# A change to a kernel

A Trainium2 kernel in raw Bass. Each change is traced through the code before it is run; then its result is given, and at the end why.

## The inputs

From the reference program:

~~~python
kernel_name = 'mk_adj_preln_d1_adj_r2_c952da'
_drawn_inputs = setup_inputs
def setup_inputs(seed: int=0):
    np.random.seed(seed)
    _w = jnp.asarray
    def _rec_inputs():
        import jax
        import jax.numpy as jnp
        _gk = jax.random.key(seed)
        x = -0.0001538 + 1 * jax.random.normal(jax.random.fold_in(_gk, 1), (128, 128, 384), jnp.float32)
        _a = jax.random.bernoulli(jax.random.fold_in(_gk, 2), 0.03125, (128, 128, 128))
        _a = jnp.logical_or(_a, jnp.swapaxes(_a, -1, -2))
        _a = jnp.logical_or(_a, jnp.eye(128, dtype=bool))
        _af = _a.astype(jnp.float32)
        _af = _af * jax.random.uniform(jax.random.fold_in(_gk, 3), (128, 128, 128), jnp.float32, 0.05, 0.999992)
        adj = _af
        return (x, adj)
    x, adj = _rec_inputs()
    def _L0_gnn_setup():
        import jax, jax.numpy as jnp
        import numpy as np
        B, N, D, H = (8, 512, 384, 12)
        HD = D // H
        def _split_heads(x):
            b, n, _ = x.shape
            return x.reshape(b, n, H, HD).transpose(0, 2, 1, 3)
        key = jax.random.key(seed)
        ks = jax.random.split(key, 10)
        input_graph = jax.random.normal(ks[0], (B, N, D), dtype=jnp.float32)
        u = jax.random.uniform(ks[1], (B, N, N), dtype=jnp.float32)
        keep = jax.random.uniform(ks[2], (B, N, N)) < 0.15
        adj = jnp.where(keep, u, 0.0)
        s = 1.0 / np.sqrt(D)
        Wq = jax.random.normal(ks[3], (D, D), dtype=jnp.float32) * s
        bq = jnp.zeros((D,), dtype=jnp.float32)
        Wk = jax.random.normal(ks[4], (D, D), dtype=jnp.float32) * s
        bk = jnp.zeros((D,), dtype=jnp.float32)
        Wv = jax.random.normal(ks[5], (D, D), dtype=jnp.float32) * s
        bv = jnp.zeros((D,), dtype=jnp.float32)
        beta = jnp.asarray(0.1, dtype=jnp.float32)
        return {'input_graph': input_graph, 'adj': adj, 'Wq': Wq, 'bq': bq, 'Wk': Wk, 'bk': bk, 'Wv': Wv, 'bv': bv, 'beta': beta}
    _L0_gnn_all = _L0_gnn_setup()
    _L0_gnn_in = {k: v for k, v in _L0_gnn_all.items() if k in ('Wq', 'bq', 'Wk', 'bk', 'Wv', 'bv', 'beta')}
    del _L0_gnn_all
    return {'x': x, 'adj': adj, 'L0_gnn_Wq': _L0_gnn_in['Wq'], 'L0_gnn_bq': _L0_gnn_in['bq'], 'L0_gnn_Wk': _L0_gnn_in['Wk'], 'L0_gnn_bk': _L0_gnn_in['bk'], 'L0_gnn_Wv': _L0_gnn_in['Wv'], 'L0_gnn_bv': _L0_gnn_in['bv'], 'L0_gnn_beta': _L0_gnn_in['beta']}
def setup_inputs(seed=0):
    import zlib
    import numpy as np
    out = dict(_drawn_inputs(seed))
    spreads = {'L0_gnn_bq': (0.0, 0.744), 'L0_gnn_bk': (0.0, 0.8), 'L0_gnn_bv': (0.0, 0.1)}
    factors = {}
    for name, (base, spread) in spreads.items():
        noise = np.random.default_rng([zlib.crc32(name.encode()), seed]).standard_normal(out[name].shape)
        drawn = base * np.exp(spread * noise) if base else spread * noise
        out[name] = jnp.asarray(drawn.astype(out[name].dtype))
    for name, factor in factors.items():
        out[name] = (out[name] * factor).astype(out[name].dtype)
    return out
~~~

## The kernel

This version passes the check below. Parts that the changes do not touch are left out, as marked.

~~~python
from contextlib import ExitStack
import concourse.bass as bass
from concourse import mybir
F32 = mybir.dt.float32
F32R = mybir.dt.float32r
BF16 = mybir.dt.bfloat16
FP16 = mybir.dt.float16
I32 = mybir.dt.int32
ALU = mybir.AluOpType
ACT = mybir.ActivationFunctionType
AX = mybir.AxisListType
HEADS = 12
# ... lines 13 to 15 left out
SHRINK = 4.0
BINADE = 1 << 23
def graph_attention_kernel(nc, x, adj, wq, bq, wk, bk, wv, bv, beta, out):
    GRAPHS, N, D = x.shape
    P = 128
    HD = D // HEADS
    HPC = P // HD
    CH = D // P
    G = 4
    STEPS = GRAPHS // G
    TOK = G * N
    SLOTS = G * CH
    CHUNKS = STEPS * SLOTS
    LAG = 0
    SCALE = float(HD) ** -0.5
    VW = HD + 1
    BLOCKS = {"q": (0, 1, 0), "k": (0, 0, 1)}
    STACK = 3 * HD
    assert N == P and TOK == 512 and HPC * N == 512
    UNITS = ([("q", c) for c in range(CH)] + [("k", c) for c in range(CH)] + [("v", j) for j in range(G)])
    NB = len(UNITS)
    QK = 2 * CH
    PARTS = ((0, 0), (1, 0), (0, 1))
    MMS = CH * len(PARTS)
    ATOMS = []
    for o, (kind, n) in enumerate(UNITS):
        ATOMS += [(o, m, D if kind == "v" else TOK) for m in range(MMS)]
# ... lines 43 to 52 left out
    PB = 3
    def bank_of(s, o):
        return (NB * s + o) % PB
    LAST = STEPS - 1
# ... lines 57 to 61 left out
    last_atoms = [(o, m, D if kind == "v" else HALF * N) for o, (kind, n) in enumerate(LAST_UNITS) for m in range(MMS)]
# ... lines 63 to 71 left out
    def units_of(s):
        return LAST_UNITS if s == LAST else UNITS
    def tokens_of(s, o):
        if s < LAST:
            return 0, G
        return (0, HALF) if o < QK + HALF else (HALF, G)
    def turn_of(s, o):
        return o if s < LAST or o < QK else o - HALF
    def pieces_of(s, u):
        if s < LAST:
            return s, PIECES[u]
        slot = SLOTS * (s - LAST) + u
        return LAST, LAST_PIECES[slot] if slot < LAST_SLOTS else []
# ... lines 85 to 98 left out
    with ExitStack() as ctx:
        def sb(name, shape, dt):
            return ctx.enter_context(nc.sbuf_tensor(name, shape, dt))
        def sem(name):
            return ctx.enter_context(nc.semaphore(name))
# ... lines 104 to 109 left out
        gap = sb("gap", [P, 2, D], I32)
        gap_row = sb("gap_row", [1, 2, D], F32)
        b_col = sb("b_col", [P, 2, CH], F32)
        bias_qk = sb("bias_qk", [P, 2, CH], F32)
        v_bound = sb("v_bound", [P, HEADS], F32)
        v_scale = sb("v_scale", [P, HEADS], F32)
        bv_row = sb("bv_row", [P, D], F32)
        beta_col = sb("beta_col", [P, 1], F32)
        half = sb("half", [P, G], F32)
        xs = sb("xs", [P, XB, G, D], F32)
        adjs = sb("adjs", [P, G, N], F32)
        mask = sb("mask", [P, 2, G, N], F32)
        weighted = sb("weighted", [P, G, N], F32)
        xb = sb("xb", [P, 2, G, D], F32)
# ... lines 124 to 129 left out
        hn = sb("hn", [P, G, D], F32)
        h_parts = sb("h_parts", [P, G, 2, D], FP16)
        hT = sb("hT", [P, 2, G, 2, CH, N], FP16)
        qT = sb("qT", [P, 2, CH, TOK], FP16)
        kT = sb("kT", [P, 2, CH, TOK], FP16)
        q_st = sb("q_st", [P, 2, HPC, CH, TOK], FP16)
        k_st = sb("k_st", [P, 2, HPC, CH, TOK], FP16)
        w_raw = (k_st[:].rearrange("p a i c t -> p (a i c t)").bitcast(F32)[:, HPC * CH * TOK - CH * 3 * D:]
                 .rearrange("p (c n) -> p c n", c=CH))
        w_sq = (q_st[:].rearrange("p a i c t -> p (a i c t)").bitcast(BF16)[:, 2 * HPC * CH * TOK - CH * 3 * D:]
                .rearrange("p (n c d) -> p n c d", n=3, c=CH))
        v_f = sb("v_f", [P, 2, D], F32)
        v1 = sb("v1", [P, 2, G, HEADS, VW], FP16)
        v2 = sb("v2", [P, 2, G, HEADS, HD], FP16)
        biased = sb("biased", [P, 2, HPC, N], F32)
        neg_max = sb("neg_max", [P, 2, HPC], F32)
        probs = sb("probs", [P, 2, HPC, N], F32)
        pT = sb("pT", [P, 2, 2, HPC, N], FP16)
        inv_sum = sb("inv_sum", [P, 2, HEADS], F32)
        on = sb("on", [P, 2, D], F32)
        ps_s = ctx.enter_context(nc.psum_tensor("ps_s", [P, 512], F32))
        ps_t = [ctx.enter_context(nc.psum_tensor(f"ps_t{b}", [P, 512], F32)) for b in range(2)]
        ps_p = [ctx.enter_context(nc.psum_tensor(f"ps_p{b}", [P, 512], F32)) for b in range(PB)]
# ... lines 153 to 158 stand in the diff
        beta_in = sem("beta_in")
        x_in = [sem(f"x_in{b}") for b in range(XB)]
        adj_in = sem("adj_in")
        q_in = [sem(f"q_in{c}") for c in range(CH)]
        k_in = [sem(f"k_in{c}") for c in range(CH)]
        stored = [sem(f"stored{b}") for b in range(2)]
# ... lines 165 to 174 left out
        b_turned = sem("b_turned")
        bias_set = sem("bias_set")
        wq_scaled = sem("wq_scaled")
        wk_scaled = sem("wk_scaled")
# ... lines 179 to 185 stand in the diff
        rstd_done = sem("rstd_done")
        shift_done = sem("shift_done")
        normed = sem("normed")
        mask_parts = sem("mask_parts")
        mask_done = sem("mask_done")
        xb_done = sem("xb_done")
        h_turned = sem("h_turned")
        first_high = sem("first_high")
        first_low = sem("first_low")
        h_high = sem("h_high")
        h_low = sem("h_low")
        hT_in = sem("hT_in")
# ... lines 198 to 206 left out
        turned = sem("turned")
        p_high_done = sem("p_high_done")
        p_low_done = sem("p_low_done")
        pv_done = sem("pv_done")
# ... lines 211 to 216 stand in the diff
        def run_steps(step):
            for s in range(STEPS + 1):
                step(s, s % 2)
        def chunk(s, par, u, behind):
# ... lines 221 to 226 left out
        def rows_of(row):
            return row.rearrange("(o d) -> o d", o=1).broadcast_to([P, D])
        W_COLS = [slice(n * D, (n + 1) * D) for n in range(3)]
        def heads_first(row):
            return row.rearrange("p (i e) -> p e i", i=HPC)
        def dims_first(row):
            return row.rearrange("p (e i) -> p e i", i=HPC)
        block = ctx.enter_context(nc.Block())
        @block.sync
        def _(sp):
            sp.dma_start(xs[:, 0, 0:G // 2], x_v[0][:, 0:G // 2]).then_inc(x_in[0], 16)
            for n, src in ((1, wk), (0, wq)):
                sp.dma_start(w_raw[:, :, W_COLS[n]], src.rearrange("(c p) n -> p c n", p=P)).then_inc(w_in[n], 16)
            sp.dma_start(xs[:, 1], x_v[1]).then_inc(x_in[1], 16)
            sp.dma_start(w_raw[:, :, W_COLS[2]], wv.rearrange("(c p) n -> p c n", p=P)).then_inc(w_in[2], 16)
            sp.dma_start(bv_row[:], rows_of(bv)).then_inc(bv_in, 16)
            sp.dma_start(beta_col[:], beta.broadcast_to([P, 1])).then_inc(beta_in, 16)
            sp.dma_start(adjs[:], adj_v[0]).then_inc(adj_in, 16)
            for s in range(2, XB - 1):
                sp.dma_start(xs[:, s], x_v[s]).then_inc(x_in[s], 16)
            def spread(s, par, kind, c, half=0):
                n, src, dst, landed = (0, qT, q_st, q_in) if kind == "q" else (1, kT, k_st, k_in)
                wait(sp, scores_done, SLOTS * (s - 1))
                sp.nop(nofuse=True)
                sp.wait_ge(qk_low, QK * (s + half) + CH * n + c + 1)
                sp.nop(nofuse=True)
                t = slice(HALF * N * half, HALF * N * (half + 1)) if s == LAST else slice(0, TOK)
# ... lines 254 to 276 stand in the diff
                sp.nop(nofuse=True)
                sp.dma_start(adjs[:], adj_v[1]).then_inc(adj_in, 16)
            def last_steps(s, par):
                if s == LAST:
# ... lines 281 to 299 left out
            def step(s, par):
# ... lines 301 to 303 left out
                if s >= LAST:
                    last_steps(s, par)
                    return
                proj, attend = 0 <= s <= STEPS - 1, 1 <= s <= STEPS
                if 2 <= s <= STEPS:
                    store(s - 2, 2)
                ahead = s + XB - 1
                if ahead < STEPS:
                    wait(sp, xb_done, G * s)
# ... lines 313 to 335 stand in the diff
                    sp.nop(nofuse=True)
                    sp.dma_start(adjs[:], adj_v[s + 1]).then_inc(adj_in, 16)
                if attend:
                    store(s - 1, 1)
            run_steps(step)
            for b in range(2):
                sp.wait_ge(stored[b], 16 * GRAPHS // 2)
        @block.gpsimd
        def _(pool):
# ... lines 345 to 349 left out
            pool.memset(half[:], -0.5).then_inc(consts_set, 1)
            pool.wait_ge(consts_set, 3)
            def rstd_of(s, par):
                wait(pool, var_done, G * (s + 1))
                wait(pool, normed, G * s)
                pool.nop(nofuse=True)
                pool.tensor_scalar(var_eps[:], mean_var[:, par, :, 1], SHRINK * SHRINK, SHRINK * SHRINK * EPS, ALU.mult,
                                   ALU.add).then_inc(eps_added, 1)
                pool.tensor_scalar(neg_mean[:], mean_var[:, par, :, 0], -1.0, None, ALU.mult).then_inc(eps_added, 1)
                pool.wait_ge(eps_added, 2 * (s + 1))
                pool.tensor_tensor(rstd[:], var_eps[:], half[:], ALU.pow).then_inc(rstd_done, 1)
                pool.wait_ge(rstd_done, s + 1)
# ... lines 362 to 372 stand in the diff
                wait(pool, biased_done, HPC * SLOTS * (s - 1))
                pool.nop(nofuse=True)
                wait(pool, mask_done, s)
                pool.tensor_scalar(mask[:, par], adjs[:], 0.0, MASKED, ALU.is_le, ALU.mult).then_inc(mask_parts, 1)
            def weighted_of(s, par):
                wait(pool, mask_done, s)
                pool.tensor_scalar(weighted[:], adjs[:], beta_col[:, 0:1], None, ALU.mult).then_inc(mask_parts, 1)
            def mask_of(s, par):
                pool.wait_ge(mask_parts, 2 * s)
                pool.tensor_tensor(mask[:, par], mask[:, par], weighted[:], ALU.add).then_inc(mask_done, 1)
            def add_bias(s, par, j):
                pool.wait_ge(x_in[s % XB], x_landed(s))
                wait(pool, added, G * (s - 2) + j + 1)
                pool.tensor_tensor(xb[:, par, j, :], xs[:, s % XB, j, :], bv_row[:], ALU.add).then_inc(xb_done, 1)
            def split_v(s, par, j):
                wait(pool, pv_done, SLOTS * (s - 2) + CH * (j + 1))
                pool.wait_ge(v_copied, G * s + j + 1)
                pool.nop(nofuse=True)
                v32 = v_f[:, j % 2].rearrange("p (h d) -> p h d", d=HD)
                pool.tensor_copy(v1[:, par, j, :, 0:HD], v32).then_inc(v_high, 1)
                pool.wait_ge(v_high, G * s + j + 1)
                pool.tensor_tensor(v2[:, par, j], v32, v1[:, par, j, :, 0:HD], ALU.subtract).then_inc(v_split, 1)
            def add_x(s, par, j):
                pool.wait_ge(scaled, G * s + j + 1)
                pool.wait_ge(xb_done, G * s + j + 1)
                pool.tensor_tensor(on[:, j % 2, :], on[:, j % 2, :], xb[:, par, j, :], ALU.add).then_inc(added, 1)
            def step(s, par):
                proj, attend = 0 <= s <= STEPS - 1, 1 <= s <= STEPS
                older = 2 <= s <= STEPS
                if 1 <= s <= LAST:
# ... lines 403 to 408 left out
                tokens, masks = 1 <= s <= STEPS - 2, 1 <= s <= STEPS - 1
                if proj:
                    add_bias(s, par, 0)
                if tokens:
                    split_tokens(s + 1, 0)
                if proj:
                    add_bias(s, par, 1)
                if tokens:
                    split_tokens(s + 1, 1)
                if older:
                    add_x(s - 2, par, 3)
                if s == STEPS:
                    for j in range(HALF, G):
                        split_v(LAST, 1 - par, j)
                if masks:
                    masked_of(s, par)
                if tokens:
                    split_tokens(s + 1, 2)
                if proj:
                    add_bias(s, par, 2)
                if attend:
                    add_x(s - 1, 1 - par, 0)
                if masks:
                    weighted_of(s, par)
                if tokens:
                    split_tokens(s + 1, 3)
                if 1 <= s <= STEPS - 3:
                    rstd_of(s + 2, par)
                if proj:
# ... lines 438 to 440 left out
                if attend:
                    add_x(s - 1, 1 - par, 1)
                if 1 <= s <= STEPS - 1:
                    split_v(s, par, 0)
                    split_v(s, par, 1)
                if 1 <= s < LAST:
# ... lines 447 to 463 stand in the diff
                    pool.tensor_copy(v1[:, par, j, :, HD], v_scale[:]).then_inc(consts_set, 1)
            pool.wait_ge(bv_in, 16)
            pool.wait_ge(beta_in, 16)
            run_steps(step)
        @block.tensor
        def _(pe):
            def bank_free(s, o):
                if s == 0 and o < PB:
                    pe.wait_ge(first_low, o + 1)
                    return
                before, last = (s, o - PB) if o >= PB else (s - 1, NB + o - PB)
                kind, n = units_of(before)[last]
                if kind == "v":
# ... lines 477 to 484 stand in the diff
            def project(s, par, o, first, end):
                kind, n = units_of(s)[o]
# ... lines 487 to 503 stand in the diff
                        col = (D if kind == "k" else 0) + n * P
                        g, end_g = tokens_of(s, o)
                        dst, stationary = bank[:, 0:(end_g - g) * N], w[:, a, c, col:col + P]
                        moving = hT[:, par, g:end_g, b, c, :]
# ... lines 508 to 510 left out
            def scores(n, g, gp, v, odd):
                j, c = v // CH, v % CH
                if j == 0 or (g == LAST and j == HALF):
                    pe.wait_ge(q_in[c], 16 * 3 * (g + 1 + j // HALF))
                    pe.wait_ge(k_in[c], 16 * 3 * (g + 1 + j // HALF))
                wait(pe, biased_done, HPC * n)
                for i in range(HPC):
                    mm = pe.matmul(ps_s[:, i * N:(i + 1) * N], q_st[0:STACK, gp, i, c, j * N:(j + 1) * N],
                                   k_st[0:STACK, gp, i, c, j * N:(j + 1) * N], start=True, stop=True)
                mm.then_inc(scores_done, 1)
            def turn_probs(n, odd):
                pe.wait_ge(exp_done, HPC * (n + 1))
                wait(pe, p_low_done, n - 1)
                for i in range(HPC):
                    mm = pe.transpose(ps_t[odd][:, i * N:(i + 1) * N], probs[:, odd, i, :], ident[:])
                mm.then_inc(turned, 1)
            def values_of(n, g, gp, v, odd):
                j, c = v // CH, v % CH
                if c == 0:
                    wait(pe, scaled, G * g + j - 1)
                    pe.wait_ge(v_split, G * g + j + 1)
                pe.wait_ge(p_low_done, n + 1)
                for i in range(HPC):
                    h = i * CH + c
                    o = ps_o[j % 2][:, h * VW:(h + 1) * VW]
                    high, low = pT[:, odd, 0, i, :], pT[:, odd, 1, i, :]
                    first, second = v1[:, gp, j, h, :], v2[:, gp, j, h, :]
                    pe.matmul(o, high, first, start=True, stop=False)
                    pe.matmul(o, low, first, start=False, stop=False)
                    mm = pe.matmul(o[:, 0:HD], high, second, start=False, stop=True)
                mm.then_inc(pv_done, 1)
            def sum_squares(n, squared):
                if n < 2:
                    pe.wait_ge(b_ready, 2 * n + 1)
                    pe.matmul(ps_n[n][:, 0:D], ones[0:1, :], b_sq[:, n, :], start=True, stop=False)
                for c in range(CH):
                    pe.wait_ge(w_squared, squared + c + 1)
                    mm = pe.matmul(ps_n[n][:, 0:D], ones[:], w_sq[:, n, c, :], start=n == 2 and c == 0, stop=c == CH - 1)
                mm.then_inc(w_summed, 1)
            def turn_row(bank, row):
                if row is gap_row:
                    pe.wait_ge(gap_copied, 1)
                for n in range(2):
                    for c in range(CH):
                        mm = pe.transpose(bank[:, n * CH + c:n * CH + c + 1], row[:, n, c * P:(c + 1) * P], ident[0:1, 0:1])
                mm.then_inc(b_turned, 1)
            def step(s, par):
                proj = 0 <= s <= STEPS - 1
                for u in range(SLOTS + (LAG + 3 if s == STEPS else 0)):
                    scored, turning, valued = (chunk(s, par, u, behind) for behind in (0, 1, 3))
# ... lines 561 to 563 left out
                    products = [(o, m) for o, first, end in runs for m in range(first, end)]
# ... lines 565 to 568 left out
                    for o, m in products[2:4]:
                        project(of, of % 2, o, m, m + 1)
                    if valued:
# ... lines 572 to 587 stand in the diff
            act.dma_start(xs[:, 0, G // 2:], x_v[0][:, G // 2:]).then_inc(x_in[0], 16)
            for i, row in enumerate((bq, bk)):
                act.dma_start(b_row[:, i, :], row.rearrange("(o d) -> o d", o=1)).then_inc(b_in, 16)
            def exps(n, odd):
                wait(act, turned, n - 1)
                for i in range(HPC):
# ... lines 594 to 613 stand in the diff
                act.wait_ge(proj_done, NB * s + o + 1)
                if kind == "v":
                    wait(act, v_split, G * s + n - 1)
                    act.activation(v_f[:, n % 2, :], bank[:, 0:D], ACT.Copy).then_inc(v_copied, 1)
                    return
                wait(act, (q_in if kind == "q" else k_in)[n], 16 * 3 * s)
                dst, b = (qT, 0) if kind == "q" else (kT, 1)
                g, end_g = tokens_of(s, o)
                act.activation(dst[:, 0, n, g * N:end_g * N], bank[:, 0:(end_g - g) * N], ACT.Identity,
                               bias=bias_qk[:, b, n:n + 1]).then_inc(qk_high, 1)
            def p_high(n, odd):
                act.wait_ge(turned, n + 1)
                wait(act, pv_done, n - 1)
                act.activation(pT[:, odd, 0], ps_t[odd][:].rearrange("p (h q) -> p h q", q=N),
                               ACT.Copy).then_inc(p_high_done, 1)
            def step(s, par):
                proj, ahead = 0 <= s <= STEPS - 1, 0 <= s <= STEPS - 2
                for u in range(SLOTS + (LAG + 1 if s == STEPS else 0)):
                    scored, turning = (chunk(s, par, u, behind) for behind in range(2))
                    if scored:
                        exps(scored[0], (u - LAG) % 2)
                    if turning:
                        p_high(turning[0], (u - LAG - 1) % 2)
# ... lines 637 to 646 stand in the diff
            def square(n):
                act.wait_ge(w_in[n], 16)
                for c in range(CH):
                    act.activation(w_sq[:, n, c], w_raw[:, c, W_COLS[n]], ACT.Square).then_inc(w_squared, 1)
            def weight_high(n, c):
# ... lines 652 to 658 stand in the diff
                act.activation(dims_first(b_pre[:, i, :]), heads_first(b_row[:, i, :]), ACT.Copy, scale=scale).then_inc(b_ready, 1)
            square(1)
            square(0)
            for j in range(G):
                normalise(0, 0, j)
# ... lines 664 to 671 stand in the diff
            act.wait_ge(bias_set, 1)
            run_steps(step)
        @block.vector
        def _(dve):
            def moments(s, j):
                dve.wait_ge(x_in[s % XB], x_landed(s))
                wait(dve, var_done, G * (s - 1) + j + 1)
                dve.bn_stats(stats[:, j, :], xs[:, s % XB, j, :]).then_inc(stats_done, 1)
            def variance(s, par, j):
                wait(dve, rstd_done, s - 1)
# ... lines 682 to 691 stand in the diff
                dve.wait_ge(qk_high, QK * s + turn_of(s, o) + 1)
                dst, b = (qT, 0) if kind == "q" else (kT, 1)
                g, end_g = tokens_of(s, o)
                t = slice(g * N, end_g * N)
                dve.scalar_tensor_tensor(out=dst[:, 1, n, t], in0=bank[:, 0:(end_g - g) * N], scalar=bias_qk[:, b, n:n + 1],
                                         in1=dst[:, 0, n, t], op0=ALU.add, op1=ALU.subtract).then_inc(qk_low, 1)
            def low_parts(s, par, u):
                of, ended = ended_in(s, u)
                for o in ended:
                    if units_of(of)[o][0] in ("q", "k"):
                        low_part(of, of % 2, o)
            def bias_scores(n, g, gp, v, odd):
                dve.wait_ge(scores_done, n + 1)
                wait(dve, exp_done, HPC * (n - 1))
# ... lines 706 to 708 left out
                for i in range(HPC):
                    dve.tensor_tensor_reduce(out=biased[:, odd, i, :], in0=ps_s[:, i * N:(i + 1) * N],
                                             in1=mask[:, gp, v // CH, :], scale=-1.0, scalar=3.0e38, op0=ALU.add,
                                             op1=ALU.min, accum_out=neg_max[:, odd, i:i + 1]).then_inc(biased_done, 1)
            def p_low(n, odd):
                dve.wait_ge(p_high_done, n + 1)
# ... lines 715 to 726 stand in the diff
                return ps_o[j % 2][:, 0:HEADS * VW].rearrange("p (h d) -> p h d", d=VW)
            def invert_sums(g, j):
                dve.wait_ge(pv_done, CH * (G * g + j + 1))
                wait(dve, scaled, G * g + j - 1)
                dve.reciprocal(inv_sum[:, j % 2, :], outputs(j)[:, :, HD]).then_inc(inverted, 1)
            def scale_out(g, j):
                dve.wait_ge(inverted, G * g + j + 1)
                wait(dve, stored[j % 2], 16 * (G // 2 * g + j // 2))
# ... lines 735 to 747 stand in the diff
                dve.tensor_tensor(bias_qk[:].rearrange("p n c -> p (n c)"), ps_s[:, 0:2 * CH],
                                  b_col[:].rearrange("p n c -> p (n c)"), ALU.mult).then_inc(bias_set, 1)
                dve.wait_ge(bias_set, 1)
            def scale_v():
                dve.wait_ge(w_summed, 3)
                dve.tensor_reduce(v_bound[:], ps_n[2][:, 0:D].rearrange("p (h d) -> p h d", d=HD), AX.X,
                                  ALU.max).then_inc(v_scaling, 1)
                v_bits, scale_bits = v_bound[:].bitcast(I32), v_scale[:].bitcast(I32)
# ... lines 756 to 758 left out
                dve.tensor_scalar(v_bits, scale_bits, -1.0, float(147 * BINADE), ALU.mult, ALU.add).then_inc(v_scaling, 1)
# ... lines 760 to 762 left out
                dve.tensor_scalar(v_bits, scale_bits, float(127 * BINADE), None, ALU.add).then_inc(v_scaling, 1)
                dve.wait_ge(v_scaling, 5)
                dve.tensor_scalar(v_scale[:], v_bound[:], 2.0 ** -14, 2.0 ** 15, ALU.max, ALU.min).then_inc(v_scaling, 1)
# ... lines 766 to 773 stand in the diff
                dve.tensor_scalar(mask[:, 0], adjs[:], 0.0, MASKED, ALU.is_le, ALU.mult).then_inc(first_masked, 1)
                dve.wait_ge(first_masked, 1)
                dve.scalar_tensor_tensor(out=mask[:, 0], in0=adjs[:], scalar=beta_col[:, 0:1], in1=mask[:, 0],
                                         op0=ALU.mult, op1=ALU.add).then_inc(mask_done, 1)
# ... lines 778 to 797 stand in the diff
                        moments(t, j)
                    if ended:
# ... lines 800 to 807 stand in the diff
            dve.wait_ge(w_summed, 1)
            dve.tensor_copy(gap[:, 1, :].bitcast(F32), ps_n[1][:, 0:D]).then_inc(qk_scaling, 1)
            dve.wait_ge(w_summed, 2)
            dve.wait_ge(qk_scaling, 1)
            dve.tensor_tensor(gap[:, 0, :], gap[:, 1, :], ps_n[0][:, 0:D].bitcast(I32), ALU.subtract).then_inc(qk_scaling, 1)
            dve.wait_ge(qk_scaling, 2)
            dve.tensor_scalar(gap[:, 1, :], gap[:, 0, :], 2, -BINADE, ALU.arith_shift_right,
                              ALU.bitwise_and).then_inc(qk_scaling, 1)
            dve.wait_ge(qk_scaling, 3)
            dve.tensor_scalar(gap[:, 0, :], gap[:, 1, :], float((127 + 1) * BINADE), None, ALU.add).then_inc(qk_scaling, 1)
# ... lines 818 to 843 stand in the diff
    import numpy as np
    import concourse.bacc as bacc
    from concourse.bass_utils import run_bass_kernel_spmd
    nc = bacc.Bacc("TRN2", target_bir_lowering=False, num_devices=1)
    arrays, args = {}, []
    for name in _INS:
# ... lines 850 to 853 left out
        args.append(nc.dram_tensor(f"in_{name}", a.shape, mybir.dt.from_np(a.dtype), kind="ExternalInput").ap())
    shape = arrays["in_x"].shape
    args.append(nc.dram_tensor("out", shape, F32, kind="ExternalOutput").ap())
    graph_attention_kernel(nc, *args)
    return run_bass_kernel_spmd(nc, [arrays], core_ids=[0]).results[0]["out"]
~~~

## The check

Each version is built for the chip and then run in the instruction-level simulator with its race detector on. The run must end, and the outputs must be finite and agree with the reference within bounds. A version can fail by a data race, a semaphore race, a deadlock, NaN or inf, wrong values, a read of memory that it has not written, or a refusal by the build. The simulator fills memory that was never written with NaN and refuses most reads of bytes that still belong to an earlier tile.

## Change 1, to the kernel above

~~~diff
--- before.py
+++ after.py
@@ -153,6 +153,7 @@
         ps_o = [ctx.enter_context(nc.psum_tensor(f"ps_o{b}", [P, 512], F32)) for b in range(2)]
         ps_n = [ps_o[0], ps_o[1], ps_t[0]]
         ps_h = ps_p
+        ps_next = [ps_o[0], ps_o[1], ps_t[1]]
         w_in = [sem(f"w_in{n}") for n in range(3)]
         b_in = sem("b_in")
         bv_in = sem("bv_in")
@@ -179,7 +180,6 @@
         wv_scaled = sem("wv_scaled")
         w_high = sem("w_high")
         w_low = sem("w_low")
-        wk_low = sem("wk_low")
         stats_done = sem("stats_done")
         var_done = sem("var_done")
         eps_added = sem("eps_added")
@@ -211,6 +211,8 @@
         inverted = sem("inverted")
         scaled = sem("scaled")
         added = sem("added")
+        last_scaled = sem("last_scaled")
+        last_added = sem("last_added")
         def wait(eng, s, value):
             if value > 0:
                 eng.wait_ge(s, value)
@@ -254,23 +256,23 @@
                 for b, part in enumerate(BLOCKS[kind]):
                     sp.dma_start(dst[HD * b:HD * (b + 1), par, :, c, t], src[:, part, c, t]).then_inc(landed[c], 16)
             def store(s, j):
-                wait(sp, added, G * s + j + 1)
+                if s == LAST and j == G - 1:
+                    sp.wait_ge(last_added, CH)
+                else:
+                    sp.wait_ge(added, G * s + j + 1)
                 sp.nop(nofuse=True)
                 sp.dma_start(out_v[s, j], on[:, j % 2, :]).then_inc(stored[j % 2], 16)
-            def turn_tokens(s, par, half):
-                rows = slice(G // 2 * half, G // 2 * (half + 1))
+            def turn_tokens(s, par, j):
                 wait(sp, proj_done, NB * (s - 1))
                 sp.nop(nofuse=True)
-                sp.wait_ge(h_low, G * (s - 1) + G // 2 * (half + 1))
+                sp.wait_ge(h_low, G * (s - 2) + j + 1)
                 sp.nop(nofuse=True)
-                sp.dma_start_transpose(hT[:, par, rows].rearrange("p j a c t -> p (j a c) t"),
-                                       h_parts[:, rows].rearrange("p j a d -> p (j a d)")).then_inc(hT_in, 16)
+                sp.dma_start_transpose(hT[:, par, j].rearrange("p a c t -> p (a c) t"),
+                                       h_parts[:, j].rearrange("p a d -> p (a d)")).then_inc(hT_in, 16)
             def first_step():
                 sp.dma_start(xs[:, XB - 1], x_v[XB - 1]).then_inc(x_in[XB - 1], 16)
                 for c in range(CH):
                     spread(0, 0, "q", c)
-                turn_tokens(1, 1, 0)
-                turn_tokens(1, 1, 1)
                 for c in range(CH):
                     spread(0, 0, "k", c)
                 sp.wait_ge(mask_done, 1)
@@ -313,23 +315,29 @@
                     wait(sp, normed, G * s)
                     sp.nop(nofuse=True)
                     sp.dma_start(xs[:, ahead % XB], x_v[ahead]).then_inc(x_in[ahead % XB], 16)
+                more = 0 <= s <= STEPS - 2
                 if proj:
                     spread(s, par, "q", 0)
+                if more:
+                    turn_tokens(s + 1, 1 - par, 0)
+                if proj:
                     spread(s, par, "q", 1)
                 if 2 <= s <= STEPS:
                     store(s - 2, 3)
-                if 0 <= s <= STEPS - 2:
-                    turn_tokens(s + 1, 1 - par, 0)
+                if more:
+                    turn_tokens(s + 1, 1 - par, 1)
                 if proj:
                     spread(s, par, "q", 2)
+                if more:
+                    turn_tokens(s + 1, 1 - par, 2)
+                if proj:
                     spread(s, par, "k", 0)
                 if attend:
                     store(s - 1, 0)
+                if more:
+                    turn_tokens(s + 1, 1 - par, 3)
                 if proj:
                     spread(s, par, "k", 1)
-                if 0 <= s <= STEPS - 2:
-                    turn_tokens(s + 1, 1 - par, 1)
-                if proj:
                     spread(s, par, "k", 2)
                 if 0 <= s <= STEPS - 2:
                     sp.wait_ge(mask_done, s + 1)
@@ -362,11 +370,11 @@
                 pool.tensor_tensor(shift[:], neg_mean[:], rstd[:], ALU.mult).then_inc(shift_done, 1)
             def split_tokens(s, j):
                 pool.wait_ge(normed, G * s + j + 1)
-                wait(pool, hT_in, 32 * (s - 1))
+                if s > 2:
+                    pool.wait_ge(hT_in, 16 * (G * (s - 3) + j + 1))
                 pool.nop(nofuse=True)
-                if s > 1:
-                    pool.tensor_copy(h_parts[:, j, 0], hn[:, j]).then_inc(h_high, 1)
-                pool.wait_ge(h_high, G * (s - 1) + j + 1)
+                pool.tensor_copy(h_parts[:, j, 0], hn[:, j]).then_inc(h_high, 1)
+                pool.wait_ge(h_high, G * (s - 2) + j + 1)
                 pool.tensor_tensor(h_parts[:, j, 1], hn[:, j], h_parts[:, j, 0], ALU.subtract).then_inc(h_low, 1)
             def masked_of(s, par):
                 pool.wait_ge(adj_in, 16 * (s + 1))
@@ -447,17 +455,21 @@
                     split_v(s, par, 2)
                 if attend:
                     add_x(s - 1, 1 - par, 2)
-                if s == STEPS:
-                    add_x(s - 1, 1 - par, 3)
+            def weight_low(n, c, rescaled):
+                low, raw, high = w[:, 1, c, W_COLS[n]], w_raw[:, c, W_COLS[n]], w[:, 0, c, W_COLS[n]]
+                if n < 2:
+                    low, raw, high = dims_first(low), heads_first(raw), dims_first(high)
+                pool.wait_ge(rescaled, c + 1)
+                pool.wait_ge(w_high, CH * n + c + 1)
+                pool.tensor_tensor(low, raw, high, ALU.subtract).then_inc(w_low, 1)
             rstd_of(0, 0)
             for c in range(CH):
-                low, raw, high = w[:, 1, c, W_COLS[1]], w_raw[:, c, W_COLS[1]], w[:, 0, c, W_COLS[1]]
-                pool.wait_ge(w_high, CH + c + 1)
-                pool.wait_ge(wk_scaled, c + 1)
-                pool.tensor_tensor(dims_first(low), heads_first(raw), dims_first(high), ALU.subtract).then_inc(wk_low, 1)
+                weight_low(0, c, wq_scaled)
+            for c in range(CH):
+                weight_low(1, c, wk_scaled)
             rstd_of(1, 1)
-            for j in range(G):
-                split_tokens(1, j)
+            for c in range(CH):
+                weight_low(2, c, wv_scaled)
             pool.wait_ge(v_scaling, 6)
             for par in range(2):
                 for j in range(G):
@@ -477,8 +489,8 @@
                     pe.wait_ge(v_copied, G * before + n + 1)
                 else:
                     pe.wait_ge(qk_low, QK * before + turn_of(before, last) + 1)
-            def turn_first(bank, c):
-                pe.wait_ge(normed, G)
+            def turn_first(s, bank, c):
+                pe.wait_ge(normed, G * (s + 1))
                 for j in range(G):
                     mm = pe.transpose(bank[:, j * N:(j + 1) * N], hn[:, j, c * P:(c + 1) * P], ident[:])
                 mm.then_inc(h_turned, 1)
@@ -487,17 +499,16 @@
                 bank = ps_p[bank_of(s, o)]
                 if first == 0:
                     bank_free(s, o)
-                if first == 0 and n == 0 and s == 0 and kind == "v":
-                    pe.wait_ge(w_low, 2 * CH)
                 for m in range(first, end):
                     c, (a, b) = m // len(PARTS), PARTS[m % len(PARTS)]
+                    if o % CH == 0 and o <= QK and s == 0 and m % len(PARTS) == 0:
+                        pe.wait_ge(w_low, o + c + 1)
                     if o == 0 and s == 0 and m % len(PARTS) == 0:
-                        pe.wait_ge(w_low, c + 1)
                         pe.wait_ge(first_low, c + 1)
-                    if o == CH and s == 0 and m % len(PARTS) == 0:
-                        pe.wait_ge(wk_low, c + 1)
-                    if o == 0 and m == 0 and s >= 1:
-                        pe.wait_ge(hT_in, 32 * s)
+                    if o == 0 and m == 0 and s == 1:
+                        pe.wait_ge(first_low, 2 * CH)
+                    if o == 0 and m == 0 and s >= 2:
+                        pe.wait_ge(hT_in, 16 * G * (s - 1))
                     if kind == "v":
                         dst, stationary, moving = bank[:, 0:D], hT[:, par, n, a, c, :], w[:, b, c, 2 * D:3 * D]
                     else:
@@ -572,16 +583,19 @@
                         values_of(*valued, (u - LAG - 3) % 2)
                     for o, m in products[4:]:
                         project(of, of % 2, o, m, m + 1)
-                    if proj:
-                        if s == 0 and u == 0:
-                            turn_row(ps_s, gap_row)
-                            sum_squares(2, 2 * CH)
+                    if s == 0 and u == 1:
+                        turn_row(ps_s, gap_row)
+                    if s == 0 and u == 3:
+                        sum_squares(2, 2 * CH)
+                    if s == 0 and u == 9:
+                        for c in range(CH):
+                            turn_first(1, ps_next[c], c)
             pe.wait_ge(consts_set, 3)
             sum_squares(1, 0)
             sum_squares(0, CH)
             turn_row(ps_t[1], b_pre)
             for c in range(CH):
-                turn_first(ps_h[c], c)
+                turn_first(0, ps_h[c], c)
             run_steps(step)
         @block.scalar
         def _(act):
@@ -594,20 +608,17 @@
                     act.wait_ge(biased_done, HPC * n + i + 1)
                     act.activation(probs[:, odd, i, :], biased[:, odd, i, :], ACT.Exp,
                                    bias=neg_max[:, odd, i:i + 1], scale=-1.0).then_inc(exp_done, 1)
-            def first_high_part(bank, c):
-                act.wait_ge(h_turned, c + 1)
-                act.activation(hT[:, 0, :, 0, c, :], bank[:].rearrange("p (j t) -> p j t", t=N),
+            def first_high_part(s, bank, c):
+                act.wait_ge(h_turned, CH * s + c + 1)
+                act.activation(hT[:, s, :, 0, c, :], bank[:].rearrange("p (j t) -> p j t", t=N),
                                ACT.Copy).then_inc(first_high, 1)
             def normalise(s, par, j):
                 act.wait_ge(shift_done, s + 1)
-                if s == 1:
-                    act.wait_ge(h_turned, CH)
-                wait(act, h_low, G * (s - 2) + j + 1)
+                if s in (1, 2):
+                    act.wait_ge(h_turned, CH * s)
+                wait(act, h_low, G * (s - 3) + j + 1)
                 act.activation(hn[:, j, :], xs[:, s % XB, j, :], ACT.Relu, bias=shift[:, j:j + 1],
                                scale=rstd[:, j:j + 1]).then_inc(normed, 1)
-                if s == 1:
-                    act.wait_ge(normed, G * s + j + 1)
-                    act.activation(h_parts[:, j, 0], hn[:, j], ACT.Copy).then_inc(h_high, 1)
             def high_part(s, par, o):
                 kind, n = units_of(s)[o]
                 bank = ps_p[bank_of(s, o)]
@@ -637,10 +648,15 @@
                     of, ended = ended_in(s, u)
                     for o in ended:
                         high_part(of, of % 2, o)
-                    if s == 0 and u == 4:
+                    if s == 0 and u == 1:
+                        square(2)
+                    if s == 0 and u == 5:
                         for c in range(CH):
                             act.wait_ge(wv_scaled, c + 1)
                             weight_high(2, c)
+                    if s == 0 and u == 9:
+                        for c in range(CH):
+                            first_high_part(1, ps_next[c], c)
                     at = NORMALISED_FIRST if s == 0 else NORMALISED
                     if ahead and u in at:
                         normalise(s + 1, 1 - par, at.index(u))
@@ -652,7 +668,7 @@
                 out, raw = w[:, 0, c, W_COLS[n]], w_raw[:, c, W_COLS[n]]
                 if n < 2:
                     out, raw = dims_first(out), heads_first(raw)
-                act.activation(out, raw, ACT.Copy, scale=1.0 if n == 1 else SHRINK).then_inc(w_high, 1)
+                act.activation(out, raw, ACT.Copy).then_inc(w_high, 1)
             act.wait_ge(b_in, 16 * 2)
             for i, scale in enumerate((SCALE, 1.0 / SHRINK)):
                 act.activation(b_sq[:, i, :], b_row[:, i, :], ACT.Square, scale=float(D) ** -0.5).then_inc(b_ready, 1)
@@ -664,8 +680,7 @@
             for c in range(CH):
                 act.wait_ge(wq_scaled, c + 1)
                 weight_high(0, c)
-                first_high_part(ps_h[c], c)
-            square(2)
+                first_high_part(0, ps_h[c], c)
             for c in range(CH):
                 act.wait_ge(wk_scaled, c + 1)
                 weight_high(1, c)
@@ -682,10 +697,10 @@
                 dve.wait_ge(stats_done, G * s + j + 1)
                 dve.nop(nofuse=True)
                 dve.bn_aggr(mean_var[:, par, j, :], stats[:, j, :]).then_inc(var_done, 1)
-            def first_low_part(bank, c):
-                dve.wait_ge(first_high, c + 1)
-                dve.tensor_tensor(hT[:, 0, :, 1, c, :], bank[:].rearrange("p (j t) -> p j t", t=N),
-                                  hT[:, 0, :, 0, c, :], ALU.subtract).then_inc(first_low, 1)
+            def first_low_part(s, bank, c):
+                dve.wait_ge(first_high, CH * s + c + 1)
+                dve.tensor_tensor(hT[:, s, :, 1, c, :], bank[:].rearrange("p (j t) -> p j t", t=N),
+                                  hT[:, s, :, 0, c, :], ALU.subtract).then_inc(first_low, 1)
             def low_part(s, par, o):
                 kind, n = units_of(s)[o]
                 bank = ps_p[bank_of(s, o)]
@@ -715,12 +730,14 @@
                 dve.tensor_tensor(pT[:, odd, 1], ps_t[odd][:].rearrange("p (h q) -> p h q", q=N), pT[:, odd, 0],
                                   ALU.subtract).then_inc(p_low_done, 1)
             def stats_in(s, u):
-                if s == 0 and u in (0, 1):
-                    return [(1, 2 * u), (1, 2 * u + 1)]
+                if s == 0 and u in (0, 1, 2):
+                    return [(1, 0), (1, 1)] if u == 0 else [(1, u + 1)]
                 if s == 0 and u in (8, 9):
                     return [(2, 2 * (u - 8)), (2, 2 * (u - 8) + 1)]
                 if s == 0:
-                    return [(3, 0), (3, 1)] if u == 10 else []
+                    return []
+                if s == 1 and u < 9:
+                    return [(3, (0, 1, 3, 4).index(u))] if u in (0, 1, 3, 4) else []
                 ahead, j = {0: (2, 2), 1: (2, 3), 9: (3, 0), 10: (3, 1)}.get(u, (STEPS, 0))
                 return [(s + ahead, j)] if s + ahead < STEPS else []
             def outputs(j):
@@ -735,13 +752,22 @@
                 dve.tensor_tensor(on[:, j % 2, :].rearrange("p (h d) -> p h d", d=HD), outputs(j)[:, :, 0:HD],
                                   inv_sum[:, j % 2, :].rearrange("p (h o) -> p h o", o=1).broadcast_to([P, HEADS, HD]),
                                   ALU.mult).then_inc(scaled, 1)
-            def weight_low(n, c):
-                low, raw, high = w[:, 1, c, W_COLS[n]], w_raw[:, c, W_COLS[n]], w[:, 0, c, W_COLS[n]]
-                if n < 2:
-                    low, raw, high = dims_first(low), heads_first(raw), dims_first(high)
-                dve.wait_ge(w_high, CH * n + c + 1)
-                dve.scalar_tensor_tensor(out=low, in0=raw, scalar=SHRINK, in1=high, op0=ALU.mult,
-                                         op1=ALU.subtract).then_inc(w_low, 1)
+            def last_outputs(c):
+                g, j = LAST, G - 1
+                sums = outputs(j)[:, c::CH]
+                inv = inv_sum[:, j % 2, c::CH]
+                part = on[:, j % 2, :].rearrange("p (h d) -> p h d", d=HD)[:, c::CH]
+                rest = xb[:, g % 2, j, :].rearrange("p (h d) -> p h d", d=HD)[:, c::CH]
+                dve.wait_ge(pv_done, CH * (G * g + j) + c + 1)
+                wait(dve, scaled, G * g + j - 1)
+                dve.reciprocal(inv, sums[:, :, HD]).then_inc(inverted, 1)
+                wait(dve, stored[j % 2], 16 * (G // 2 * g + j // 2))
+                dve.wait_ge(inverted, G * g + j + c + 1)
+                dve.tensor_tensor(part, sums[:, :, 0:HD], inv.rearrange("p (h o) -> p h o", o=1).broadcast_to([P, HPC, HD]),
+                                  ALU.mult).then_inc(last_scaled, 1)
+                dve.wait_ge(xb_done, G * g + j + 1)
+                dve.wait_ge(last_scaled, c + 1)
+                dve.tensor_tensor(part, part, rest, ALU.add).then_inc(last_added, 1)
             def scale_biases():
                 dve.wait_ge(b_copied, 1)
                 dve.wait_ge(b_turned, 2)
@@ -766,8 +792,9 @@
                 dve.wait_ge(v_scaling, 6)
                 for c in range(CH):
                     w_c = w_raw[:, c, W_COLS[2]].rearrange("p (h d) -> p h d", d=HD)
-                    dve.tensor_tensor(w_c, w_c, v_scale[:].rearrange("p (h o) -> p h o", o=1).broadcast_to([P, HEADS, HD]),
-                                      ALU.mult).then_inc(wv_scaled, 1)
+                    by_head = v_scale[:].rearrange("p (h o) -> p h o", o=1).broadcast_to([P, HEADS, HD])
+                    dve.scalar_tensor_tensor(out=w_c, in0=w_c, scalar=SHRINK, in1=by_head, op0=ALU.mult,
+                                             op1=ALU.mult).then_inc(wv_scaled, 1)
             def first_mask():
                 dve.wait_ge(adj_in, 16)
                 dve.wait_ge(beta_in, 16)
@@ -778,20 +805,24 @@
             def step(s, par):
                 proj, ahead = 0 <= s <= STEPS - 1, 0 <= s <= STEPS - 2
                 for u in range(SLOTS + (LAG + 3 if s == STEPS else 0)):
-                    if s == 0 and u == 5:
+                    if s == 0 and u == 0:
+                        scale_biases()
+                    if s == 0 and u == 10:
                         for c in range(CH):
-                            weight_low(2, c)
-                    if s == 0 and u == 10:
+                            first_low_part(1, ps_next[c], c)
                         first_mask()
                     scored, turned_late, valued = (chunk(s, par, u, behind) for behind in (0, 2, 3))
-                    ended = valued is not None and valued[3] % CH == CH - 1
+                    last = valued is not None and valued[1] == LAST and valued[3] // CH == G - 1
+                    ended = valued is not None and valued[3] % CH == CH - 1 and not last
                     if scored:
                         bias_scores(*scored, (u - LAG) % 2)
                     if turned_late:
                         p_low(turned_late[0], (u - LAG) % 2)
                     low_parts(s, par, u - 1)
-                    if s == 0 and u == 3:
+                    if s == 0 and u == 4:
                         scale_v()
+                    if last:
+                        last_outputs(valued[3] % CH)
                     if ended:
                         invert_sums(valued[1], valued[3] // CH)
                     for t, j in stats_in(s, u):
@@ -800,8 +831,6 @@
                         scale_out(valued[1], valued[3] // CH)
                     for t, j in stats_in(s, u):
                         variance(t, t % 2, j)
-                    if s == 0 and u == 0:
-                        scale_biases()
             for j in range(G):
                 moments(0, j)
                 variance(0, 0, j)
@@ -818,26 +847,26 @@
             dve.wait_ge(qk_scaling, 4)
             def scale_q(c):
                 w_c = w_raw[:, c, W_COLS[0]]
-                dve.scalar_tensor_tensor(out=w_c, in0=w_c, scalar=SCALE, in1=gap[:, 0, :].bitcast(F32), op0=ALU.mult,
+                dve.scalar_tensor_tensor(out=w_c, in0=w_c, scalar=SCALE * SHRINK, in1=gap[:, 0, :].bitcast(F32), op0=ALU.mult,
                                          op1=ALU.mult).then_inc(wq_scaled, 1)
-            scale_q(0)
+            def scale_k(c):
+                w_c = w_raw[:, c, W_COLS[1]]
+                dve.tensor_tensor(w_c, w_c, gap[:, 1, :].bitcast(F32), ALU.mult).then_inc(wk_scaled, 1)
+            for c in range(CH):
+                scale_q(c)
             dve.tensor_scalar(gap[:, 1, :], gap[:, 0, :], -1.0, float((254 + 2) * BINADE), ALU.mult,
                               ALU.add).then_inc(qk_scaling, 1)
-            scale_q(1)
-            weight_low(0, 0)
-            scale_q(2)
-            first_low_part(ps_h[0], 0)
-            for c in range(1, CH):
-                weight_low(0, c)
-                first_low_part(ps_h[c], c)
             dve.wait_ge(b_turned, 1)
             dve.tensor_copy(b_col[:].rearrange("p n c -> p (n c)"), ps_t[1][:, 0:2 * CH]).then_inc(b_copied, 1)
+            first_low_part(0, ps_h[0], 0)
             dve.wait_ge(qk_scaling, 5)
+            scale_k(0)
+            first_low_part(0, ps_h[1], 1)
             dve.tensor_copy(gap_row[:].rearrange("p n (e i) -> p n e i", i=HPC),
                             gap[0:1].bitcast(F32).rearrange("p n (i e) -> p n e i", i=HPC)).then_inc(gap_copied, 1)
-            for c in range(CH):
-                w_c = w_raw[:, c, W_COLS[1]]
-                dve.tensor_tensor(w_c, w_c, gap[:, 1, :].bitcast(F32), ALU.mult).then_inc(wk_scaled, 1)
+            first_low_part(0, ps_h[2], 2)
+            scale_k(1)
+            scale_k(2)
             run_steps(step)
 _INS = ["x", "adj", "L0_gnn_Wq", "L0_gnn_bq", "L0_gnn_Wk", "L0_gnn_bk", "L0_gnn_Wv", "L0_gnn_bv", "L0_gnn_beta"]
 def kernel(**inputs):
~~~

### Trace

1. The hunks, in order.
- `ps_next` aliases ps_o[0], ps_o[1], ps_t[1].
- Semaphore `wk_low` goes; `last_scaled` and `last_added` come.
- SP: `store` picks its wait, and `turn_tokens` works per token block j (h_low, hT_in) and is dropped from `first_step`.
- SP step: four transposes are placed among the spreads.
- Pool: `split_tokens` has new counts, `add_x(LAST, 3)` is gone, and `weight_low` moves to Pool.
- PE: `turn_first(s, ...)`, the w_low/first_low/hT_in waits, and later places for `turn_row`, `sum_squares(2)` and `turn_first(1)`.
- ACT: `first_high_part(s)`, no h_parts copy, `square(2)` at u=1, weight_high(2) at u=5, first_high(1) at u=9, and no scale in weight_high.
- DVE: `first_low_part(s)`, a new stats schedule, `last_outputs`, SHRINK folded into the scalings, and a reordered prologue.

2. Are the weights the same numbers? Before, q and v took `SHRINK` in both high and low, and k took 1.0. Now q is scaled by `SCALE * SHRINK`, v by `SHRINK` times v_scale, and k by gap alone. High is a plain Copy and low is raw minus high, so the values match.

3. The w_low counts. Pool issues n=0, 1, 2, giving 1..9. PE waits `o + c + 1` at o=0, 3, 6, giving 1..3, 4..6, 7..9. Pool reaches n=2 after `rstd_of(1, 1)`, which needs var_done 8. The stats of step 1 now run at u=0, 1, 2, and normed 4 comes from the ACT prologue. v_scaling and wv_scaled come from DVE u=4, after PE's `sum_squares(2)` at u=3, which needs ACT `square(2)` at u=1. By atom cost (41472 over 12 slots, 3456 each) the first v unit starts at u=8. There is no cycle here.

4. `scale_biases` now sits at the head of DVE u=0 and waits b_turned 2, which PE gives at the end of u=1. By then PE has run about 13 atoms, using first_low 1..3 and w_low 1..3. All of these precede DVE's steps or come from Pool. bank_free first needs qk_low at o=3, near u=4. This closes.

5. Aliases. w_raw starts at f32 element 2688 of k_st, whose parity 0 ends at 3072, so the k spread of step 0 overwrites Wq chunk 0. Its new late reader is Pool's weight_low(0, 0). w_low 1 gates PE's first product, then qk_low, then SP. w_sq begins at 8832, beyond 6144, so it lies in q_st's parity 1, which is first written in step 1. Both are ordered.

6. ps_next at s=0, u=9. The old readers of ps_o[0], ps_o[1] and ps_t[1] are DVE prologue instructions before the last first_low, and PE waited for first_low 3. ACT reads a bank after its h_turned, and DVE reads it after its first_high. PE waits first_low 6 at s=1, o=0, before turn_probs rewrites ps_t[1] at u=2 and values rewrite ps_o at u=3. `turn_first(1)` needs normed 8, while ACT's first_high(1) stands before any normalise at u=9. NORMALISED_FIRST is left out, so a cycle through a slot of 9 or more can be neither shown nor excluded.

7. hn and h_parts. normalise(2) waits h_turned 6. normalise(3, j) waits h_low j+1, and h_low now starts with step 2. split_tokens(2) has count base 0, and SP waits `G * (s - 2) + j + 1`. PE at s=2 waits 64, which is four transposes.

8. Can Pool's intermediate wait `16 * (G * (s - 3) + j + 1)` be met by mixed increments? Four transposes share hT_in and may be in flight together, and the Trainium skill warns of exactly this sharing. Pool first waits `normed` of step s. normalise(s, j) follows that slot's exps on ACT. From u=1 on, those exps need a score that PE issues after its step's full hT_in wait, so all four have landed. For u=0 the deciding PE order and NORMALISED are left out. PE's own full wait is sound: SP issues the next step's transposes only after `spread(s, par, "q", 0)`, whose qk_low follows it.

9. Stats. Step 2 is taken at s=0, u=8, 9. Step 3 is at s=1, u=0, 1, 3, 4. Step 4 is at s=1, u=9, 10 and s=2, u=0, 1. None is missing or doubled. rstd_of(3) needs var_done 16, given at u=4.

10. `last_outputs(c)` with g=31, j=3. Heads c::3 match `h = i * CH + c`. inverted stands at 127 and the waits are 128, 129, 130. stored[1] must reach 16*63, the store of j=1. last_added ends at 3 and SP waits 3. Before, the reads of ps_o[1] came only after all three chunks of j (`CH * (G*g + j + 1)`). Now DVE reads after pv_done 382, when only chunk 381 is complete. What holds PE from writing chunk 382 into the same bank?

11. PE in `values_of(382)`: c=1, so the `scaled` wait is skipped. v_split was needed at c=0 only. The remaining wait is `p_low_done` 383. DVE's slot u=12 of s=STEPS issues p_low(382) first, which makes p_low_done 383, and only then `last_outputs(0)`. So when DVE starts `reciprocal(inv, sums[:, :, HD])` on ps_o[1], PE is already free for chunk 382. At u=13 PE has no scores, transposes or projections left, so it runs twelve matmuls into ps_o[1]. The same occurs between last_outputs(1) and chunk 383.

12. Are the bytes disjoint? Yes: heads 0, 3, 6, 9 are read and heads 1, 4, 7, 10 written, so no value is stale. `start=True` clears only bits. But the Trainium skill's PSUM page says that a TensorE write and a VectorE read of one bank and quadrant at once collide even at disjoint columns, and that guarding must go by bank. Both use all 128 partitions of one bank, and no semaphore separates them.

13. Operands of the added work: Pool's subtracts touch SBUF only; `last_outputs` has at most one PSUM input per instruction. Its add reads xb after xb_done 128 and `on` after last_scaled c+1. These are legal.

14. Weighing. Arithmetic, counts and aliases hold. The two points resting on omitted lines (steps 6 and 8) show no fault. The one finding is ps_o[1] in the last graph group: PE writes chunks 382 and 383 while DVE reads 381 and 382, released by nearly the same event. The forecast is a PSUM bank conflict there; doubt remains over whether disjoint columns of one bank are reported.

Verdict before the run: it fails with a data race (chance of passing: 40 in 100).

### Result

The version failed with a data race.

~~~text
PsumBankConflict: PSUM bank conflict (core 0): PE WRITE(ps_o1) and the earlier DVE READ(ps_o1) both use PSUM bank 7, partitions 0-31, and nothing orders them: the earlier instruction is DVE instruction #4195 and engine PE is only synchronized with DVE instructions through #4194.
Prior Instruction I-30100 : DVE Reciprocal wait:S[scaled]>=126 out=[dt.float32@inv_sum_set+12:[[24, 128], [3, 4]]] in=[dt.float32@ps_o1_set+32:[[512, 128], [99, 4]]]  update:S[inverted]++1
Current Instruction I-18484 :  PE Matmult wait:S[p_low_done]>=383 out=[dt.float32@ps_o1_set+33:[[512, 128], [1, 33]]] in=[dt.float16@v1_set+2805:[[3168, 128], [1, 33]], dt.float16@pT_set:[[2048, 128], [1, 128]]] start_tensor_calc=True stop_tensor_calc=False tile_size=(128, 128) tile_position=(0, 0) 
~~~

## Trying a fix

Steps 10 to 12 found this: bank 7 is `ps_o[1]`; DVE #4195 is `last_outputs(0)`'s reciprocal, waiting `scaled` 126. PE's chunk 382 writes from column 33, released by `p_low_done` 383. PE must wait for each slice's last bank read, `last_scaled`, before both chunks 382 and 383.

~~~diff
--- before.py
+++ after.py
@@ -541,4 +541,6 @@
                     wait(pe, scaled, G * g + j - 1)
                     pe.wait_ge(v_split, G * g + j + 1)
+                if g == LAST and j == G - 1:
+                    wait(pe, last_scaled, c)
                 pe.wait_ge(p_low_done, n + 1)
                 for i in range(HPC):
~~~

The multiply that raises `last_scaled` follows the reciprocal, so counts 1 and 2 order all of DVE's earlier bank reads before chunks 382 and 383. No cycle appears: `last_outputs(c)` needs `pv_done` 382 + c, given by chunks PE has already run, and the next p_low precedes it or follows without needing PE's blocked values. The run reached almost its end before failing, so the remaining doubt is a late fault in the output tail or wrong values. Chance of passing: 90 in 100.

The patched version passed the check.

The run confirms that PE's waits for `last_scaled` 1 and 2 leave no conflict and no deadlock that the check reports, and that the outputs agree; the patched version was not run on a chip. The argument against a cycle did not name the wait of `last_outputs` for `stored[1]`, which the multiply must also pass before PE is released. SP's stores of the last group stand in lines left out, so for that wait the absence of a deadlock rests on the run. The patch cures the fault. It gives up the overlap of chunks 382 and 383 with DVE's preceding bank reads. The early per-chunk `last_outputs` stays, and DVE's adds may still overlap PE.

## Why change 1 failed

The rule that decides the case comes from the Trainium skill's page on PSUM: a TensorE write meeting a VectorE read in one bank and quadrant raises an error and mostly corrupts the read, even at disjoint columns. A chip would be harmed whenever the two overlap (not run). Before the change, `invert_sums` protected these lines: it waited `CH * (G * g + j + 1)` = 384, after all writes of that block.

The trace in hindsight. The forecast before the run was right. Step 11 decided it by finding that p_low(382) releases PE's next chunk just before DVE starts its read. Step 12 supplied the rule for disjoint columns, and the result settles step 14's doubt about whether they are reported. Steps 6 and 8 leaned on left-out lines (`NORMALISED_FIRST`, `NORMALISED`, part of PE's order). The patched version keeps those parts and passes, so the checker objects to neither, though that pass settles nothing about a chip. The second pair in step 11, last_outputs(1) against chunk 383, follows from the same code but is not named by the message; the patched version orders it too.

To carry over. When a consumer that waited for a whole group of matmuls is split to read each part early, check that the producer's next part goes to another PSUM bank, goes to other 32-partition quadrants of the same bank, or waits for the read. Disjoint columns of one bank and quadrant do not suffice.
